# A change to a kernel

A Trainium2 kernel in raw Bass. Each change is traced through the code before it is run; then its result is given, and at the end why.

## The reference

~~~python
import numpy as np
import jax
import jax.numpy as jnp
def _softmax(x, axis=-1):
    return jax.nn.softmax(x, axis=axis)
def _gelu(x):
    return jax.nn.gelu(x, approximate=True)
def _silu(x):
    return jax.nn.silu(x)
def _sigmoid(x):
    return jax.nn.sigmoid(x)
def _layernorm(x, axis=-1, eps=1e-05):
    m = jnp.mean(x, axis=axis, keepdims=True)
    v = jnp.var(x, axis=axis, keepdims=True)
    return (x - m) / jnp.sqrt(v + eps)
def _scatter_add(tgt, idx, src, axis=0):
    return tgt.at[idx].add(src)
def _segment_sum(src, seg, n):
    return jax.ops.segment_sum(src, seg, n)
kernel_name = 'mk_gnn_preln_d1_gnn_r8_57709c'
def setup_inputs(seed: int=0):
    np.random.seed(seed)
    _w = jnp.asarray
    def _rec_inputs():
        import jax
        import jax.numpy as jnp
        _gk = jax.random.key(seed)
        x = -0.0003713 + 1 * jax.random.normal(jax.random.fold_in(_gk, 1), (12500, 128), jnp.float32)
        src = jax.random.randint(jax.random.fold_in(_gk, 2), (200000,), 0, 12500, jnp.int32)
        dst = jax.random.randint(jax.random.fold_in(_gk, 3), (200000,), 0, 12500, jnp.int32)
        _o = jnp.argsort(dst, stable=True)
        src = src[_o]
        dst = dst[_o]
        return (x, src, dst)
    x, src, dst = _rec_inputs()
    def _L0_gnn_setup():
        import jax, jax.numpy as jnp
        import numpy as np
        N, E, D, H = (12500, 75000, 128, 512)
        key = jax.random.key(seed)
        ks = jax.random.split(key, 9)
        s = 0.05
        return {'z': jax.random.normal(ks[0], (N, D), dtype=jnp.float32), 'edge_index': jax.random.randint(ks[1], (2, E), 0, N, dtype=jnp.int64), 'Wg': jax.random.normal(ks[2], (D, D), dtype=jnp.float32) * s, 'Ws': jax.random.normal(ks[3], (D, D), dtype=jnp.float32) * s, 'bg': jnp.zeros((D,), dtype=jnp.float32), 'W1': jax.random.normal(ks[4], (D, H), dtype=jnp.float32) * s, 'b1': jnp.zeros((H,), dtype=jnp.float32), 'W2': jax.random.normal(ks[5], (H, H), dtype=jnp.float32) * s, 'b2': jnp.zeros((H,), dtype=jnp.float32), 'W3': jax.random.normal(ks[6], (H, D), dtype=jnp.float32) * s, 'b3': jnp.zeros((D,), dtype=jnp.float32)}
    _L0_gnn_all = _L0_gnn_setup()
    _L0_gnn_in = {k: v for k, v in _L0_gnn_all.items() if k in ('Wg', 'Ws', 'bg', 'W1', 'b1', 'W2', 'b2', 'W3', 'b3')}
    del _L0_gnn_all
    return {'x': x, 'src': src, 'dst': dst, 'L0_gnn_Wg': _L0_gnn_in['Wg'], 'L0_gnn_Ws': _L0_gnn_in['Ws'], 'L0_gnn_bg': _L0_gnn_in['bg'], 'L0_gnn_W1': _L0_gnn_in['W1'], 'L0_gnn_b1': _L0_gnn_in['b1'], 'L0_gnn_W2': _L0_gnn_in['W2'], 'L0_gnn_b2': _L0_gnn_in['b2'], 'L0_gnn_W3': _L0_gnn_in['W3'], 'L0_gnn_b3': _L0_gnn_in['b3']}
def reference(x, src, dst, L0_gnn_Wg, L0_gnn_Ws, L0_gnn_bg, L0_gnn_W1, L0_gnn_b1, L0_gnn_W2, L0_gnn_b2, L0_gnn_W3, L0_gnn_b3):
    import jax
    import jax.numpy as jnp
    def _L0_gnn_ref(z, edge_index, Wg, Ws, bg, W1, b1, W2, b2, W3, b3):
        import jax, jax.numpy as jnp
        import numpy as np
        N, E, D, H = (12500, 75000, 128, 512)
        src, dst = (edge_index[0], edge_index[1])
        n = z.shape[0]
        msgs = z[src]
        agg = jax.ops.segment_sum(msgs, dst, num_segments=n)
        deg = jax.ops.segment_sum(jnp.ones((src.shape[0],), z.dtype), dst, num_segments=n)
        agg = agg / jnp.maximum(deg, 1.0)[:, None]
        h = jax.nn.relu(agg @ Wg + z @ Ws + bg)
        h = jnp.tanh(h @ W1 + b1)
        h = jnp.tanh(h @ W2 + b2)
        return h @ W3 + b3
    edge_index = jnp.stack([src, dst])
    h = jnp.maximum(_layernorm(x, axis=-1), 0.0)
    x = x + _L0_gnn_ref(h, edge_index, L0_gnn_Wg, L0_gnn_Ws, L0_gnn_bg, L0_gnn_W1, L0_gnn_b1, L0_gnn_W2, L0_gnn_b2, L0_gnn_W3, L0_gnn_b3)
    return x
_drawn_inputs = setup_inputs
def setup_inputs(seed=0):
    import zlib
    import numpy as np
    out = dict(_drawn_inputs(seed))
    spreads = {'L0_gnn_bg': (0.0, 0.1),
     'L0_gnn_b1': (0.0, 0.1),
     'L0_gnn_b2': (0.0, 0.1),
     'L0_gnn_b3': (0.0, 0.1)}
    factors = {}
    for name, (base, spread) in spreads.items():
        noise = np.random.default_rng([zlib.crc32(name.encode()), seed]).standard_normal(out[name].shape)
        drawn = base * np.exp(spread * noise) if base else spread * noise
        out[name] = jnp.asarray(drawn.astype(out[name].dtype))
    for name, factor in factors.items():
        out[name] = (out[name] * factor).astype(out[name].dtype)
    return out
~~~

## The kernel

This version passes the check below. Parts that the changes do not touch are left out, as marked.

~~~python
from contextlib import ExitStack
import numpy as np
import concourse.bass as bass
from concourse import mybir
ALU = mybir.AluOpType
ACT = mybir.ActivationFunctionType
AX = mybir.AxisListType
F32 = mybir.dt.float32
F16 = mybir.dt.float16
I32 = mybir.dt.int32
P = 128
ROWS = 16
DVE_ROWS = 4
GT = 8
RG = 8
RING = RG * GT
RW = 258
RAWG = 8
OWN = 4
BLK = 256
SUB = 128
W = 19
REACH = 21
PB = 32
PERIOD_STEPS = (4, 4, 2, 4, 4, 2, 4, 2, 4, 4, 2, 4, 2, 4, 2, 4, 4)
UT = 36
UCH = 4
CT = UT // UCH
PIECE = 6
# ... lines 30 to 38 stand in the diff
MIXED_TILES = {3: 4, 4: W}
def at(eng, sem, value):
    if not isinstance(value, int) or value > 0:
        eng.wait_ge(sem, value)
def wait_alone(eng, sem, value, passed):
    eng.wait_ge(sem, value)
    eng.sem_inc(passed)
def gnn_program(nc, x, src, dst, Wg, Ws, bg, W1, b1, W2, b2, W3, b3, out):
    N, D = x.shape
    E = src.shape[0]
    H = W1.shape[1]
    HC = H // P
    NT = BLK // P
    TILES = -(-E // P)
    BLOCKS = -(-N // BLK)
    SUBS = BLOCKS * NT
    UNITS = BLOCKS - PB
    STEPS = PB * NT
    GROUPS = 2 * STEPS + 1
# ... lines 58 to 62 left out
    IC = -(-TILES // P)
# ... lines 64 to 66 left out
    TB = -(-IC // 4)
    PAD_FROM = FULLQ // 32 * 32
    RAWT = RAWG * GT
    OFF = 2 * N
# ... lines 71 to 76 stand in the diff
    UT0 = PB * BLK * E // (N * P) - 20
    UC = IC * P - UT0
# ... lines 79 to 83 left out
    def window_first(s):
        return 16 * s - 16
    def is_unit(m):
        return m >= PB
    PERIODS, ORDER = [], [0, 1, 2]
    for n, count in enumerate(PERIOD_STEPS):
        s0 = PERIODS[-1][0][-1] + 1 if PERIODS else 8
        blocks = [s0 // 2 - 1] + [PB + n - 1] * (n > 0) + [s0 // 2] * (count == 4)
# ... lines 92 to 95 left out
    PLACE = {m: k for k, m in enumerate(ORDER)}
    assert sorted(ORDER) == list(range(BLOCKS))
    with ExitStack() as ctx:
        def sb(name, shape, dt):
            return ctx.enter_context(nc.sbuf_tensor(name, shape, dt))
        def sem(name):
            return ctx.enter_context(nc.semaphore(name))
        table = nc.dram_tensor("h_table", (N, 2 * D), F16, kind="Internal").ap()
# ... lines 104 to 116 left out
        iota = sb("iota", [P, BLK], F32)
# ... lines 118 to 121 left out
        base_tab = sb("base_tab", [P, SUBS], F32)
        first_row = sb("first_row", [1, SUBS], F32)
        iota16 = sb("iota16", [P, P], F16)
# ... lines 125 to 131 stand in the diff
        ring = sb("ring", [P, RING * RW], F16)
        ring_tiles = ring[:].rearrange("p (t w) -> p t w", w=RW)
# ... lines 134 to 137 left out
        idx_all = sb("idx_all", [P, IC * P], I32)
        dst_all = sb("dst_all", [P, IC * P], F32)
# ... lines 140 to 142 left out
        reach_row = dense[0:1, 2 * GT * P:2 * GT * P + SUBS]
# ... lines 144 to 150 stand in the diff
        weight = sb("weight", [P, 2], F32)
# ... lines 152 to 156 left out
        mean_rows = sb("mean_rows", [P, MEAN_BUFS + NT, D], F32)
        group_all = sb("group_all", [P, UC], F16)
# ... lines 159 to 165 stand in the diff
        general = sb("general", [1, 1], I32)
        xin = sb("xin", [P, CHUNKS * ROWS + RR, D], F32)
# ... lines 168 to 189 stand in the diff
        split = [arena[:, k * SPLIT:(k + 1) * SPLIT].bitcast(I32) for k in range(8)]
        A_EARLY = 2 * RAWG * GT * D
# ... lines 192 to 213 left out
        banks = ctx.enter_context(nc.psum_tensor("banks", [P, 8, 512], F32))
# ... lines 215 to 224 left out
        l3_ps = [banks[:, 4 + c % 2, (c // 2) * BLK:(c // 2 + 1) * BLK] for c in range(HC)]
        raw_rel_ps = banks[:, 7, 0:2 * GT].rearrange("p (b t) -> p b t", b=2)
# ... lines 227 to 234 stand in the diff
        qT_ps = banks[:, 7, P:2 * P]
        turn_ps = [banks[:, b, :] for b in (4, 5, 6, 7, 0, 1, 2, 3)]
# ... lines 237 to 250 left out
        iota_ready = sem("iota_ready")
        consts_ready = sem("consts_ready")
        turned = sem("turned")
        idx_turned = sem("idx_turned")
# ... lines 255 to 266 left out
        raw_in = [sem(f"raw_in{s}") for s in range(RAWG)]
# ... lines 268 to 273 left out
        dve_scaled = sem("dve_scaled")
# ... lines 275 to 281 stand in the diff
        raw_rel_held = sem("raw_rel_held")
# ... lines 283 to 285 left out
        base_made = sem("base_made")
        split_done = sem("split_done")
        unit_placed = sem("unit_placed")
        hits_ready = sem("hits_ready")
        group_count_ready = sem("group_count_ready")
# ... lines 291 to 297 stand in the diff
        q_done = sem("q_done")
# ... lines 299 to 304 left out
        wide_ready = sem("wide_ready")
# ... lines 306 to 313 left out
        seg_done = sem("seg_done")
# ... lines 315 to 340 left out
        gen_idx_ready = sem("gen_idx_ready")
# ... lines 342 to 407 left out
        def _(sp):
# ... lines 409 to 486 left out
            with sp.If(repeat):
                again_over_blocks(sp, again)
                sp.wait_ge(out_in, 2 * 16 * NT * BLOCKS)
        @block.gpsimd
        def _(pool):
            nc.gpsimd.memset(ident[:], 0.0).then_inc(ident_zero, 1)
            pool.wait_ge(ident_zero, 1)
            nc.gpsimd.affine_select(out=ident[:], in_=ident[:], compare_op=ALU.not_equal, fill=1.0, base=0,
                                    pattern=[[-1, P]], channel_multiplier=1).then_inc(ident_ready, 1)
            nc.gpsimd.iota(iota[:], pattern=[[1, BLK]], base=0, channel_multiplier=0,
                           allow_small_or_imprecise_dtypes=True).then_inc(iota_ready, 1)
            pool.wait_ge(ident_ready, 1)
# ... lines 499 to 505 stand in the diff
            pool.wait_ge(raw_idx_in, 16)
            for g in range(RAWG):
                for j in range(GT):
                    nc.gpsimd.indirect_dma_start(
                        out=raw_rows(g)[:, j, :], out_offset=None, in_=x,
                        in_offset=bass.IndirectOffsetOnAxis(ap=raw_idx[:, g, j:j + 1], axis=0),
# ... lines 512 to 540 stand in the diff
                    over_all_tiles(pool, m, gather_tile)
                    wait_alone(pool, gen_seg, (m + 1) * TILES, issuing)
                    pool.inc_swdge_sem([gen_gathered], [16 * TILES], mode="sub")
        @block.tensor
        def _(pe):
            pe.wait_ge(ident_ready, 1)
            for b in range(2 * TB):
                k, c0 = b // TB, b % TB * 4
                pe.wait_ge(stage_cast, k + 1)
                for c in range(c0, min(c0 + 4, IC)):
                    mm = nc.tensor.transpose(turn_ps[b][:, (c - c0) * P:(c - c0 + 1) * P],
# ... lines 552 to 600 left out
            def turn_own(slot):
                for t in range(NT):
                    for half in range(2):
                        mm = nc.tensor.matmul(own_ps[:, t * P:(t + 1) * P], tblk[:, slot, t, half * D:(half + 1) * D],
                                              ident16[:], start=(half == 0), stop=(half == 1))
                return mm
            def turn_rows(k, slot, use, means, mean_count, buf):
                at(pe, pre_ready, k)
                pe.wait_ge(tblk_in[slot], 16 * NT * use)
                turn_own(slot)
                pe.wait_ge(means, mean_count)
                for t in range(NT):
                    mm = nc.tensor.transpose(mean_ps[:, t * P:(t + 1) * P], mean_rows[:, buf + t, :], ident[:])
                mm.then_inc(pre_turned, 1)
            def turn(k):
                slot, use = slot_use(k)
                turn_rows(k, slot, use, *mean_of(ORDER[k]))
# ... lines 618 to 625 stand in the diff
                pe.wait_ge(oh_rank_ready, UCH * n + c + 1)
                for t in range(CT):
                    mm = nc.tensor.matmul(q_ps, oh_rank[:, c % 2, t],
                                          oh_pay[:, c * CT + t].rearrange("p k g -> p (k g)"),
                                          start=(c == 0 and t == 0), stop=(c == UCH - 1 and t == CT - 1))
                mm.then_inc(q_done, 1)
# ... lines 632 to 686 left out
            def layer3(m, k, beside=None):
                w = width(m)
                for c in range(HC):
                    for q in range(HC):
                        if c == 0 and q % 2 == 0:
                            pe.wait_ge(h2_ready, HC * k + q + 2)
                        if c >= 2 and q == 0:
                            pe.wait_ge(h3_ready, HC * k + c - 1)
                        mm = nc.tensor.matmul(l3_ps[c][:, 0:w], w2[:, q, c * P:(c + 1) * P], h2T[:, q, 0:w],
                                              start=(q == 0), stop=(q == HC - 1))
                        if q == HC - 1:
                            mm.then_inc(l3_done, 1)
                        if beside:
                            beside(HC * c + q)
# ... lines 701 to 751 left out
            def period(n):
# ... lines 753 to 779 left out
                if len(steps) == 4:
# ... lines 781 to 798 left out
                    lead = None
                    def beside_third(slot):
                        nonlocal lead
                        if slot == 3:
                            lead = begin_sums(steps[3])
                        if slot >= 4:
                            sum_tiles(steps[3], lead, some(W, 12, slot - 4))
# ... lines 806 to 814 stand in the diff
                turn_out(kt)
# ... lines 816 to 819 left out
            pe.wait_ge(dst_turned, TB)
# ... lines 821 to 867 left out
        def _(act):
# ... lines 869 to 961 left out
            def take_pairs(n, pairs):
                for pr in pairs:
                    act.wait_ge(pair_done, PAIRS * n + pr + 1)
                    if pr == 0:
                        at(act, sum_done, NP * n)
                    wide_of = min(2, HI - 2 * pr)
# ... lines 968 to 973 stand in the diff
                nc.scalar.copy(q_sb[:, 0:2 * HI], q_ps).then_inc(q_ready, 1)
            def take_codes(n):
                act.wait_ge(qT_done, n + 1)
                at(act, codes_out, 16 * n)
                nc.scalar.copy(qlT[:], qT_ps).then_inc(qlT_ready, 1)
            def period(n):
                _steps, blocks = PERIODS[n]
# ... lines 981 to 986 left out
# ... lines 987 to 992 stand in the diff
                    pr += count
                third = blocks[-1] if len(blocks) == 3 or not n else None
                if n:
                    unit = blocks[1]
# ... lines 997 to 1017 left out
                take_rows(PLACE[PERIODS[n + 1][1][0]])
            first_layers(0, 0)
# ... lines 1020 to 1025 stand in the diff
            take_q(0)
# ... lines 1027 to 1052 left out
        def _(dve):
# ... lines 1054 to 1093 left out
            def norm_low(c):
# ... lines 1095 to 1097 left out
                nc.vector.scalar_tensor_tensor(out=tab[0:p, c * ROWS:c * ROWS + rows, D:2 * D],
                                               in0=hval[0:p, s, 0:rows, 0:D],
                                               scalar=0.0, in1=tab[0:p, c * ROWS:c * ROWS + rows, 0:D],
                                               op0=ALU.max, op1=ALU.subtract).then_inc(pair_ready, 1)
            def take_idx():
                for q in range(TB):
                    n = min(4, IC - 4 * q)
                    dve.wait_ge(turned, q + 1)
                    nc.vector.tensor_copy(idx_by_chunk[:, 4 * q:4 * q + n],
                                          turn_ps[q][:, 0:n * P].rearrange("p (c q) -> p c q", c=n)).then_inc(idx_turned, 1)
# ... lines 1108 to 1135 stand in the diff
            def take_leads():
# ... lines 1137 to 1139 left out
                nc.vector.tensor_scalar(unit_reach[:], begun_ps[:, STEPS:SUBS:NT], float(1 + UT0), 0.0,
                                        ALU.subtract, ALU.max).then_inc(reach_ready, 1)
                dve.wait_ge(reach_ready, 2)
                nc.vector.tensor_scalar(unit_row[:], unit_reach[:], float(UC - UT), None, ALU.min
                                        ).then_inc(lead_ready, 1)
# ... lines 1145 to 1150 stand in the diff
                nc.vector.tensor_scalar(high, sources, 11, 3, ALU.logical_shift_right, ALU.logical_shift_left)
# ... lines 1152 to 1168 left out
            def make_raw_onehot(i):
# ... lines 1170 to 1176 left out
                nc.vector.tensor_tensor(raw_onehot[:, b], iota[:, 0:P].unsqueeze(1).to_broadcast([P, GT, P]),
                                        raw_rel_ps[:, b].unsqueeze(2).to_broadcast([P, GT, P]),
                                        ALU.is_equal).then_inc(raw_onehot_ready, 1)
            def spread_onehot(s, q, n, dsts):
                b = q % 2
                held = (early_rel_ps if s < FIRST + 2 else rel_ps)[:, b, 0:n]
                at(dve, onehot_ready, s - 4)
                nc.vector.tensor_scalar(held, dsts, base_tab[:, s:s + 1], None, ALU.subtract).then_inc(rel_held, 1)
                dve.wait_ge(rel_held, s - 2)
                nc.vector.tensor_tensor(onehot[:, b, 0:n], iota16[:].unsqueeze(1).to_broadcast([P, n, P]),
                                        held.unsqueeze(2).to_broadcast([P, n, P]), ALU.is_equal
                                        ).then_inc(onehot_ready, 1)
# ... lines 1189 to 1197 stand in the diff
                raw_sum, raw_number = sums[:, RAW_AT:RAW_AT + D], sums[:, RAW_AT + D:RAW_AT + D + 1]
                high, low, number = sums[:, 0:D], sums[:, D:2 * D], sums[:, 2 * D:2 * D + 1]
                if s in MIXED_TILES:
                    dve.wait_ge(seg_done, s - 2)
# ... lines 1202 to 1205 left out
                if s in MIXED_TILES:
                    nc.vector.tensor_tensor(counts[:, s:s + 1], number, raw_count[:], ALU.add).then_inc(weight_ready, 1)
# ... lines 1208 to 1229 left out
            def finish(s):
# ... lines 1231 to 1236 left out
                dve.wait_ge(weight_ready, FIRST + s + 1)
# ... lines 1238 to 1241 left out
                dve.wait_ge(high_part_ready, s - 2)
# ... lines 1243 to 1303 stand in the diff
                if p < WSLOTS:
                    at(dve, sum_done, NP * (n - 1) + WSLOTS + p + 1)
                elif p < NP + WSLOTS:
                    dve.wait_ge(pair_done, PAIRS * n + -(-PIECES[p - WSLOTS][1] // 2))
                else:
                    dve.wait_ge(sum_done, NP * n + p - WSLOTS - NP + 1)
            def match_codes(n, pieces):
                for p in pieces:
                    lo, hi = PIECES[p]
                    if p == 0:
                        dve.wait_ge(codes_in, 16 * (n + 1))
                    take_wide(n, p)
                    for j in range(2):
                        ins = nc.vector.tensor_scalar(wide_l[:, p % WSLOTS, 0:hi - lo, j, :],
                                                      codes[:, lo * P:hi * P].rearrange("p (g w) -> p g w", w=P),
                                                      code_ptr[:, j:j + 1], None, ALU.is_equal)
                    ins.then_inc(wide_ready, 1)
            def match_nodes(n, pieces):
                for p in pieces:
                    lo, hi = PIECES[p]
                    take_wide(n, NP + p)
                    for g in range(lo, hi):
                        ins = nc.vector.tensor_scalar(wide[:, (NP + p) % WSLOTS, g - lo], node16[:], qd[:, g:g + 1], None,
                                                      ALU.is_equal)
                    ins.then_inc(wide_ready, 1)
# ... lines 1329 to 1360 left out
            def residual(k):
                slot, use = slot_use(k)
                dve.wait_ge(xblk_in[slot], 16 * NT * use)
                add_residual(k, slot)
            def add_residual(k, slot):
                dve.wait_ge(l4_done, k + 1)
# ... lines 1367 to 1375 stand in the diff
            def period(n):
                steps, blocks = PERIODS[n]
                last = n == UNITS - 1
                k = PLACE[blocks[0]]
                if not last:
                    place_edges(n + 1)
# ... lines 1382 to 1419 stand in the diff
                norm_stats(c + 1)
# ... lines 1421 to 1460 left out
            raw_finish(4)
# ... lines 1462 to 1476 stand in the diff
            residual(1)
# ... lines 1478 to 1485 left out
            dve.wait_ge(unit_mean_done, NT * UNITS)
            dve.wait_ge(mean_done, STEPS)
            nc.vector.tensor_reduce(total[:], counts[:], AX.X, ALU.add).then_inc(total_ready, 1)
            residual(LAST_UNIT)
            dve.wait_ge(verdict_turned, 1)
            nc.vector.tensor_scalar(general[:], verdict_ps, float(E), None, ALU.not_equal).then_inc(general_ready, 1)
# ... lines 1492 to 1498 stand in the diff
                    wait_alone(dve, gen_seg, n, dve_passed)
                def general_block(m, k):
# ... lines 1501 to 1506 left out
                    dve.wait_ge(gen_xblk_in, 16 * NT * (m + 1))
# ... lines 1508 to 1524 left out
~~~

## The check

Each version is built for the chip and then run in the instruction-level simulator with its race detector on. The run must end, and the outputs must be finite and agree with the reference within bounds. A version can fail by a data race, a semaphore race, a deadlock, NaN or inf, wrong values, a read of memory that it has not written, or a refusal by the build. The simulator fills memory that was never written with NaN and refuses most reads of bytes that still belong to an earlier tile.

## Change 1, to the kernel above

~~~diff
--- before.py
+++ after.py
@@ -30,9 +30,10 @@
 WIDEST = 7
 WSLOTS = 4
 PAIRS_BETWEEN = (1, 1, 2, 1, 1, 2, 1, 2, 1, 1, 2, 1, 1, 2, 1, 2)
-ARENA = 29268
+ARENA = 29638
 RAW_AT = 264
 SCALE = 1024.0
+FAR = 32.0
 EPS = 1e-5
 RAW_STEPS = ((0, 1, 2), (1, 2, 3, 4), (3, 4, 5, 6), (5, 6, 7), (7,))
 RAW_PAIRS = [(s, g) for s, groups in enumerate(RAW_STEPS) for g in groups]
@@ -71,6 +72,7 @@
     FIRST = len(RAW_STEPS)
     MEAN_BUFS = 4
     HI = 8 * CHUNKS + 1
+    HG = HI + HI % 2
     PAIRS = -(-HI // 2)
     PIECES = [(a, a + PIECE if a + WIDEST < HI else HI) for a in range(0, HI - 1, PIECE)]
     NP = len(PIECES)
@@ -125,7 +127,6 @@
         node16 = sb("node16", [P, BLK], F16)
         code_ptr = sb("code_ptr", [P, 2], F32)
         before16 = sb("before16", [P, P], F16)
-        upto16 = sb("upto16", [P, P], F16)
         eps = sb("eps", [P, 1], F32)
         primed = sb("primed", [P, 1], F32)
         dense = sb("dense", [P, (2 * HC + 3) * BLK + NT * D], F32)
@@ -144,7 +145,7 @@
         lead_row = sb("lead_row", [1, SUBS], I32)
         unit_reach = sb("unit_reach", [1, UNITS], F32)
         unit_row = sb("unit_row", [1, UNITS], I32)
-        idx_slot = sb("idx_slot", [P, RG // 2, 2 * GT], I32)
+        general_idx = sb("general_idx", [P, 1], I32)
         counts = sb("counts", [P, SUBS], F32)
         total = sb("total", [P, 1], F32)
         raw_count = sb("raw_count", [P, 1], F32)
@@ -159,7 +160,9 @@
         code_all = sb("code_all", [P, UC], F16)
         inside = sb("inside", [P, UT], F32)
         outside = sb("outside", [P, UT], F32)
-        group_count = sb("group_count", [P, HI + 1], F16)
+        earlier_sum = outside
+        group16 = sb("group16", [P, 2 * UT], F16)
+        carry16 = sb("carry16", [P, HG], F16)
         q_sb = sb("q_sb", [P, P], F32)
         qd = sb("qd", [P, HI], F32)
         qlT = sb("qlT", [P, P], F16)
@@ -168,22 +171,24 @@
         tab = xin[:].bitcast(F16)
         arena = sb("arena", [P, ARENA], F16)
         A_LB = HI * RW
-        GW = UT + 1
-        A_SCAN = A_LB + HI * GW
-        A_PAY = A_SCAN + HI * GW
+        A_COUNT = A_LB + UT * HG
+        A_EARLIER = A_COUNT + UT // 2 * HG
+        A_PAY = A_EARLIER + UT * UT
         A_OHR = A_PAY + 2 * UT * HI
         A_W = A_OHR + 2 * CT * P
         unit_msgs = arena[:, 0:A_LB].rearrange("p (g w) -> p g w", w=RW)
         codes = arena[:, A_LB:A_LB + HI * P]
-        hits_row = arena[:, A_LB:A_SCAN]
-        hits = hits_row.rearrange("p (g t) -> p g t", t=GW)
-        places_row = arena[:, A_SCAN:A_PAY]
-        places = places_row.rearrange("p (g t) -> p g t", t=GW)
+        hits = arena[:, A_LB:A_COUNT].rearrange("p (t g) -> p t g", g=HG)
+        group_count = arena[:, A_COUNT:A_EARLIER].rearrange("p (t g) -> p t g", g=HG)
+        earlier = arena[:, A_EARLIER:A_PAY].rearrange("p (d t) -> p d t", t=UT)
         oh_pay = arena[:, A_PAY:A_OHR].rearrange("p (t k g) -> p t k g", k=2, g=HI)
+        group_of = group16[:, UT:2 * UT]
+        group_before = bass.AP(tensor=group_of.tensor, offset=0, ap=[group_of.ap[0], [1, UT], [1, UT]])
         oh_rank = arena[:, A_OHR:A_W].rearrange("p (b t w) -> p b t w", b=2, t=CT)
         wide = arena[:, A_W:A_W + WSLOTS * WIDEST * BLK].rearrange("p (s g d) -> p s g d", s=WSLOTS, d=BLK)
         wide_l = arena[:, A_W:A_W + WSLOTS * WIDEST * BLK].rearrange("p (s g j w) -> p s g j w", s=WSLOTS, g=WIDEST, j=2)
-        assert HI * P <= A_OHR - A_LB and HI * GW <= 3 * PIECE * P and 2 * HI * GW <= 5 * PIECE * P
+        assert HI * P <= A_OHR - A_LB and A_EARLIER - A_LB <= 4 * PIECE * P and A_PAY - A_LB <= 6 * PIECE * P
+        assert HG % 2 == 0 and UT % 4 == 0 and HI <= HG
         raw = arena[:, 0:2 * RAWG * GT * D].bitcast(F32).rearrange("p (g j d) -> p g j d", g=RAWG, j=GT)
         hval = arena[:, A_OHR:A_OHR + 4 * ROWS * (D + 2)].bitcast(F32).rearrange("p (s r d) -> p s r d", s=2, r=ROWS)
         SPLIT = 2 * UC
@@ -227,8 +232,8 @@
         unit_ps = [banks[:, 6 + b, :] for b in range(2)]
         place_ps = banks[:, 1, 0:3 * UT].rearrange("p (k t) -> p k t", k=3)
         rank_ps = banks[:, 1, 3 * UT:4 * UT]
-        zero_ps = banks[:, 1, 4 * UT:4 * UT + 1]
-        rel_ps = banks[:, 1, 5 * UT:5 * UT + 2 * W].rearrange("p (b j) -> p b j", b=2)
+        iota_ps = banks[:, 1, 6 * UT + 2 * W:6 * UT + 2 * W + HG]
+        rel_ps = banks[:, 1, 6 * UT:6 * UT + 2 * W].rearrange("p (b j) -> p b j", b=2)
         early_rel_ps = banks[:, 7, 2 * GT:2 * GT + 2 * W].rearrange("p (b j) -> p b j", b=2)
         carry_ps = banks[:, 2, 512 - HI:512]
         q_ps = banks[:, 7, 0:2 * HI]
@@ -275,7 +280,6 @@
         high_ready = sem("high_ready")
         pair_ready = sem("pair_ready")
         table_in = [sem(f"table_in{s}") for s in range(2)]
-        idx_ready = sem("idx_ready")
         issuing = sem("issuing")
         dve_passed = sem("dve_passed")
         gathered = [sem(f"gathered{s}") for s in range(RG)]
@@ -291,7 +295,8 @@
         carry_done = sem("carry_done")
         carry_taken = sem("carry_taken")
         oh_pay_ready = sem("oh_pay_ready")
-        scanned = sem("scanned")
+        halves_counted = sem("halves_counted")
+        earlier_ready = sem("earlier_ready")
         picked_ready = sem("picked_ready")
         rank_ready = sem("rank_ready")
         oh_rank_ready = sem("oh_rank_ready")
@@ -499,7 +504,9 @@
             nc.gpsimd.tensor_copy(ident16[:], ident[:]).then_inc(ident_ready, 1)
             nc.gpsimd.iota(threshold[:], pattern=[[0, 1]], base=0, channel_multiplier=SUB,
                            allow_small_or_imprecise_dtypes=True).then_inc(iota_ready, 1)
-            nc.gpsimd.iota(base_tab[:], pattern=[[SUB, SUBS]], base=0, channel_multiplier=0,
+            nc.gpsimd.iota(base_tab[:, 0:STEPS], pattern=[[SUB, STEPS]], base=0, channel_multiplier=0,
+                           allow_small_or_imprecise_dtypes=True).then_inc(iota_ready, 1)
+            nc.gpsimd.iota(base_tab[:, STEPS:SUBS], pattern=[[SUB, SUBS - STEPS]], base=STEPS * SUB - 1, channel_multiplier=0,
                            allow_small_or_imprecise_dtypes=True).then_inc(iota_ready, 1)
             nc.gpsimd.iota(first_row[:], pattern=[[16, SUBS]], base=-15, channel_multiplier=0,
                            allow_small_or_imprecise_dtypes=True).then_inc(iota_ready, 1)
@@ -512,29 +519,26 @@
                     ).then_inc(raw_in[g], 16)
             table_whole(pool)
             pool.wait_ge(turned, 2 * TB)
-            def gather_group(g, k):
+            pool.wait_ge(idx_turned, TB)
+            def gather_group(g):
                 for j in range(GT):
                     nc.gpsimd.indirect_dma_start(
-                        out=ring_tiles[:, k * GT + j, 0:2 * D], out_offset=None, in_=table,
-                        in_offset=bass.IndirectOffsetOnAxis(ap=idx_slot[:, k // 2, k % 2 * GT + j:k % 2 * GT + j + 1], axis=0),
-                    ).then_inc(gathered[k], 16)
-            def gather_pair(pair, k):
-                wait_alone(pool, idx_ready, pair - RAWG // 2 + 1, issuing)
-                gather_group(2 * pair, k)
-                gather_group(2 * pair + 1, k + 1)
-            with pool.Fori(1, GROUPS // RG) as i:
-                for k in range(0, RG, 2):
-                    gather_pair(i * (RG // 2) + k // 2, k)
-            for pair in range(GROUPS // RG * (RG // 2), GROUPS // 2):
-                gather_pair(pair, 2 * pair % RG)
-            wait_alone(pool, idx_ready, GROUPS // 2 - RAWG // 2 + 1, issuing)
-            gather_group(GROUPS - 1, (GROUPS - 1) % RG)
+                        out=ring_tiles[:, g % RG * GT + j, 0:2 * D], out_offset=None, in_=table,
+                        in_offset=bass.IndirectOffsetOnAxis(ap=idx_all[:, g * GT + j:g * GT + j + 1], axis=0),
+                    ).then_inc(gathered[g % RG], 16)
+            for pair in range(RAWG // 2, GROUPS // 2):
+                if pair >= RAWG:
+                    wait_alone(pool, seg_done, pair - 5, issuing)
+                gather_group(2 * pair)
+                gather_group(2 * pair + 1)
+            wait_alone(pool, seg_done, GROUPS // 2 - 5, issuing)
+            gather_group(GROUPS - 1)
             with pool.If(is_general(pool)):
                 def gather_tile(t, n):
                     wait_alone(pool, gen_idx_ready, n, issuing)
                     nc.gpsimd.indirect_dma_start(
                         out=ring_tiles[:, 0, 0:2 * D], out_offset=None, in_=table,
-                        in_offset=bass.IndirectOffsetOnAxis(ap=idx_slot[:, 0, 0:1], axis=0),
+                        in_offset=bass.IndirectOffsetOnAxis(ap=general_idx[:, 0:1], axis=0),
                     ).then_inc(gen_gathered, 16)
                 with pool.Fori(0, BLOCKS) as m:
                     pool.sem_inc(gen_counting)
@@ -618,8 +622,9 @@
             def carry_groups(n):
                 pe.wait_ge(group_count_ready, n + 1)
                 pe.wait_ge(oblk_ready, PLACE[PERIODS[n - 1][1][0]] if n else 1)
-                nc.tensor.matmul(carry_ps, before16[:], group_count[:, 1:HI + 1], start=True, stop=False)
-                nc.tensor.matmul(carry_ps, upto16[:], group_count[:, 0:HI], start=False, stop=True).then_inc(carry_done, 1)
+                for t in range(UT // 4):
+                    mm = nc.tensor.matmul(carry_ps, before16[:], group_count[:, t, 0:HI], start=(t == 0), stop=(t == UT // 4 - 1))
+                mm.then_inc(carry_done, 1)
             def place_chunk(n, c):
                 if c == 0:
                     at(pe, pair_taken, PAIRS * n)
@@ -806,9 +811,11 @@
                     layer3(third, kt, beside_third)
                 else:
                     kt = k + 1
-                    layer3(unit, kt)
-                    place_chunk(n + 1, 0)
-                    place_chunk(n + 1, 1)
+                    def beside_short(slot):
+                        if slot == 9:
+                            place_chunk(n + 1, 0)
+                            place_chunk(n + 1, 1)
+                    layer3(unit, kt, beside_short)
                 layer4(kt)
                 place_chunk(n + 1, 2)
                 place_chunk(n + 1, 3)
@@ -968,6 +975,10 @@
                     nc.scalar.copy(unit_msgs[:, 2 * pr:2 * pr + wide_of, 0:2 * D],
                                    unit_ps[pr % 2][:, 0:wide_of * 2 * D].rearrange("p (g d) -> p g d", d=2 * D)
                                    ).then_inc(pair_taken, 1)
+            def take_carry(n):
+                act.wait_ge(carry_done, n + 1)
+                at(act, picked_ready, 2 * n)
+                nc.scalar.copy(carry16[:, 0:HI], carry_ps).then_inc(carry_taken, 1)
             def take_q(n):
                 act.wait_ge(q_done, UCH * (n + 1))
                 at(act, qd_held, n)
@@ -987,6 +998,8 @@
                 for slot, count in enumerate(PAIRS_BETWEEN):
                     if slot % HC == HC - 1:
                         after_layer3(first, k, [slot // HC])
+                    if slot == 9 and n < UNITS - 1:
+                        take_carry(n + 1)
                     if slot == HC * HC - 1 and n:
                         take_rows(k + 1)
                     take_pairs(n, range(pr, pr + count))
@@ -1020,6 +1033,7 @@
             after_layer3(0, 0)
             take_out(0)
             first_layers(1, 1)
+            take_carry(0)
             after_layer3(1, 1)
             take_out(1)
             take_rows(2)
@@ -1108,28 +1122,25 @@
                 dve.wait_ge(idx_turned, TB)
                 dve.wait_ge(raw_idx_in, 16)
                 nc.vector.tensor_copy(idx_all[:, 0:RAWT], raw_idx.rearrange("p g j -> p (g j)"))
-                for pair in range(RAWG // 2, RAWG):
-                    nc.vector.tensor_copy(idx_slot[:, pair % (RG // 2)], idx_all[:, pair * 2 * GT:(pair + 1) * 2 * GT]
-                                          ).then_inc(idx_ready, 1)
             def count_ring():
                 dve.wait_ge(turned, 2 * TB)
                 nc.vector.memset(ring_tiles[:, :, 2 * D:2 * D + 1], 1.0)
             def make_bases():
-                dve.wait_ge(iota_ready, 4)
+                dve.wait_ge(iota_ready, 5)
                 nc.vector.tensor_copy(iota16[:], iota[:, 0:P])
                 nc.vector.tensor_scalar(node16[:], iota[:], 1.0, None, ALU.add)
                 nc.vector.tensor_scalar(code_ptr[:, 0:1], threshold[:], 1.0 / SUB, 1.0, ALU.mult, ALU.add
                                         ).then_inc(base_made, 1)
                 dve.wait_ge(base_made, 1)
                 nc.vector.tensor_scalar(code_ptr[:, 1:2], code_ptr[:, 0:1], float(P), None, ALU.add)
-                nc.vector.memset(group_count[:, 0:1], 0.0)
-                nc.vector.tensor_scalar(upto16[:], node16[:, 0:P], code_ptr[:, 0:1], -1.0, ALU.is_ge, ALU.mult)
+                nc.vector.memset(group16[:, 0:UT], -1.0)
+                nc.vector.memset(carry16[:], 0.0)
                 nc.vector.tensor_scalar(before16[:], node16[:, 0:P], code_ptr[:, 0:1], None, ALU.is_gt
                                         ).then_inc(base_made, 1)
                 dve.wait_ge(base_made, 2)
             def take_windows():
                 dve.wait_ge(first_spread, 1)
-                dve.wait_ge(iota_ready, 4)
+                dve.wait_ge(iota_ready, 5)
                 nc.vector.tensor_scalar(mask, first_ps, threshold[:, 0:1], None, ALU.is_lt).then_inc(mask_ready, 1)
                 dve.wait_ge(mask_ready, 1)
                 nc.vector.tensor_reduce(begun[:], mask, AX.X, ALU.add).then_inc(begun_ready, 1)
@@ -1145,6 +1156,8 @@
                 nc.vector.tensor_scalar(lead_row[:], reach_row, 0.0, float(REACH), ALU.max, ALU.min
                                         ).then_inc(lead_ready, 1)
                 dve.wait_ge(lead_ready, 2)
+                read_lead(FIRST)
+                read_unit_lead(0)
             def split_sources():
                 sources = idx_all[:, UT0:UT0 + UC]
                 high, row, late, half, tenth, odd, part, code = split
@@ -1189,9 +1202,15 @@
             def make_mixed_onehot(s):
                 n = MIXED_TILES[s]
                 spread_onehot(s, s % 4, n, dst_all[:, RAWT:RAWT + n])
+            leads, unit_leads = {}, {}
+            def read_lead(s):
+                leads[s] = dve.value_load(lead_row[0:1, s:s + 1], min_val=0, max_val=REACH)
+            def read_unit_lead(n):
+                unit_leads[n] = dve.value_load(unit_row[0:1, n:n + 1], min_val=0, max_val=UC - UT)
             def make_onehot(s):
-                lead = dve.value_load(lead_row[0:1, s:s + 1], min_val=0, max_val=REACH)
-                spread_onehot(s, s % 4, W, dst_all[:, bass.ds(lead + window_first(s), W)])
+                spread_onehot(s, s % 4, W, dst_all[:, bass.ds(leads[s] + window_first(s), W)])
+                if s + 1 < STEPS:
+                    read_lead(s + 1)
             def raw_finish(s):
                 b = s % 2
                 sums = seg_ps[b]
@@ -1243,61 +1262,75 @@
                 dve.wait_ge(pre_turned, PLACE[(s - MEAN_BUFS) // NT] + 1)
                 nc.vector.scalar_tensor_tensor(out=mean_rows[:, s % MEAN_BUFS], in0=low, scalar=sub_share[:, b:b + 1],
                                                in1=high_part[:, b], op0=ALU.mult, op1=ALU.add).then_inc(mean_done, 1)
-            def fill_idx(pair, slot):
-                nc.vector.tensor_copy(idx_slot[:, slot], idx_all[:, bass.ds(pair * 2 * GT, 2 * GT)]).then_inc(idx_ready, 1)
             def place_edges(n):
-                lead = dve.value_load(unit_row[0:1, n:n + 1], min_val=0, max_val=UC - UT)
+                lead = unit_leads[n]
                 at(dve, wide_ready, 2 * NP * (n - 1) + WSLOTS)
                 at(dve, oh_rank_ready, UCH * n)
                 nc.vector.tensor_copy(place_ps[:, 1], code_all[:, bass.ds(lead, UT)])
                 nc.vector.tensor_scalar(place_ps[:, 2], dst_all[:, bass.ds(lead + UT0, UT)],
-                                        base_tab[:, (n + PB) * NT:(n + PB) * NT + 1], 1.0, ALU.subtract, ALU.add
+                                        base_tab[:, (n + PB) * NT:(n + PB) * NT + 1], -FAR, ALU.subtract, ALU.max
                                         ).then_inc(unit_placed, 1)
                 dve.wait_ge(unit_placed, 4 * n + 1)
                 nc.vector.tensor_scalar(inside[:], place_ps[:, 2], 1.0, float(BLK), ALU.max, ALU.min
                                         ).then_inc(unit_placed, 1)
                 dve.wait_ge(unit_placed, 4 * n + 2)
-                nc.vector.tensor_tensor(outside[:], place_ps[:, 2], inside[:], ALU.subtract).then_inc(unit_placed, 1)
+                nc.vector.scalar_tensor_tensor(out=outside[:], in0=place_ps[:, 2], scalar=float(BLK) + FAR, in1=inside[:],
+                                               op0=ALU.min, op1=ALU.subtract).then_inc(unit_placed, 1)
                 dve.wait_ge(unit_placed, 4 * n + 3)
-                nc.vector.scalar_tensor_tensor(out=place_ps[:, 0], in0=outside[:], scalar=512.0,
+                nc.vector.scalar_tensor_tensor(out=group_of, in0=outside[:], scalar=512.0,
                                                in1=group_all[:, bass.ds(lead, UT)], op0=ALU.mult, op1=ALU.add
                                                ).then_inc(unit_placed, 1)
                 dve.wait_ge(unit_placed, 4 * n + 4)
-                nc.vector.tensor_tensor(hits[:, :, 1:GW], iota16[:, 0:HI].unsqueeze(2).to_broadcast([P, HI, UT]),
-                                        place_ps[:, 0].unsqueeze(1).to_broadcast([P, HI, UT]), ALU.is_equal
-                                        ).then_inc(hits_ready, 1)
+                nc.vector.tensor_tensor(hits, iota_ps.unsqueeze(1).to_broadcast([P, UT, HG]),
+                                        group_of.unsqueeze(2).to_broadcast([P, UT, HG]), ALU.is_equal).then_inc(hits_ready, 1)
+                if n + 1 < UNITS:
+                    read_unit_lead(n + 1)
                 dve.wait_ge(hits_ready, n + 1)
             def count_groups(n):
+                half, quarter = UT // 2, UT // 4
                 at(dve, carry_done, n)
-                with nc.allow_low_precision(reason="counts of at most UT edges are exact in float16"):
-                    nc.vector.tensor_reduce(group_count[:, 1:HI + 1], hits[:, :, 1:GW], AX.X, ALU.add
-                                            ).then_inc(group_count_ready, 1)
+                nc.vector.tensor_tensor(group_count, hits[:, 0:half], hits[:, half:UT], ALU.add).then_inc(halves_counted, 1)
+                dve.wait_ge(halves_counted, n + 1)
+                nc.vector.tensor_tensor(group_count[:, 0:quarter], group_count[:, 0:quarter], group_count[:, quarter:half], ALU.add
+                                        ).then_inc(group_count_ready, 1)
+            def count_earlier(n):
+                half, quarter = UT // 2, UT // 4
+                at(dve, wide_ready, 2 * NP * (n - 1) + WSLOTS + 2)
+                nc.vector.tensor_tensor(earlier, group_of.unsqueeze(1).to_broadcast([P, UT, UT]), group_before, ALU.is_equal
+                                        ).then_inc(earlier_ready, 1)
+                dve.wait_ge(earlier_ready, 4 * n + 1)
+                nc.vector.tensor_tensor(earlier[:, 0:half], earlier[:, 0:half], earlier[:, half:UT], ALU.add
+                                        ).then_inc(earlier_ready, 1)
+                dve.wait_ge(earlier_ready, 4 * n + 2)
+                nc.vector.tensor_tensor(earlier[:, 0:quarter], earlier[:, 0:quarter], earlier[:, quarter:half], ALU.add
+                                        ).then_inc(earlier_ready, 1)
+                dve.wait_ge(earlier_ready, 4 * n + 3)
+                nc.vector.tensor_reduce(earlier_sum[:], earlier[:, 0:quarter].rearrange("p d t -> p t d"), AX.X, ALU.add
+                                        ).then_inc(earlier_ready, 1)
             def load_edges(n):
                 at(dve, wide_ready, 2 * NP * (n - 1) + NP)
                 for k in range(2):
-                    ins = nc.vector.tensor_tensor(oh_pay[:, :, k].rearrange("p t g -> p g t"), hits[:, :, 1:GW],
-                                                  place_ps[:, 1 + k].unsqueeze(1).to_broadcast([P, HI, UT]), ALU.mult)
+                    ins = nc.vector.tensor_tensor(oh_pay[:, :, k], hits[:, :, 0:HI],
+                                                  place_ps[:, 1 + k].unsqueeze(2).to_broadcast([P, UT, HI]), ALU.mult)
                 ins.then_inc(oh_pay_ready, 1)
-            def take_carry(n):
-                dve.wait_ge(carry_done, n + 1)
-                nc.vector.tensor_copy(hits[:, :, 0:1], carry_ps.unsqueeze(2)).then_inc(carry_taken, 1)
-            def scan_places(n):
+                dve.wait_ge(oh_pay_ready, n + 1)
+            def rank_edges(n):
                 dve.wait_ge(carry_taken, n + 1)
-                at(dve, wide_ready, 2 * NP * (n - 1) + NP)
-                nc.vector.tensor_tensor_scan(places_row, zero_ps.to_broadcast([P, HI * GW]), hits_row, 0.0, ALU.add, ALU.add
-                                             ).then_inc(scanned, 1)
-            def rank_edges(n):
-                dve.wait_ge(scanned, n + 1)
-                nc.vector.tensor_tensor(places[:, :, 1:GW], places[:, :, 1:GW], hits[:, :, 1:GW], ALU.mult
+                nc.vector.tensor_tensor(hits, hits, carry16[:].unsqueeze(1).to_broadcast([P, UT, HG]), ALU.mult
                                         ).then_inc(picked_ready, 1)
-                dve.wait_ge(picked_ready, n + 1)
-                nc.vector.tensor_reduce(rank_ps, places[:, :, 1:GW].rearrange("p g t -> p t g"), AX.X, ALU.add
-                                        ).then_inc(rank_ready, 1)
-                dve.wait_ge(rank_ready, n + 1)
+                dve.wait_ge(picked_ready, 2 * n + 1)
+                nc.vector.tensor_tensor(hits[:, :, 0:HG // 2], hits[:, :, 0:HG // 2], hits[:, :, HG // 2:HG], ALU.add
+                                        ).then_inc(picked_ready, 1)
+                dve.wait_ge(picked_ready, 2 * n + 2)
+                nc.vector.tensor_reduce(rank_ps, hits[:, :, 0:HG // 2], AX.X, ALU.add).then_inc(rank_ready, 1)
+                dve.wait_ge(rank_ready, 2 * n + 1)
+                dve.wait_ge(earlier_ready, 4 * n + 4)
+                nc.vector.tensor_tensor(rank_ps, rank_ps, earlier_sum[:], ALU.add).then_inc(rank_ready, 1)
+                dve.wait_ge(rank_ready, 2 * n + 2)
             def spread_ranks(n, chunks):
                 for c in chunks:
                     at(dve, q_done, UCH * n + max(c - 1, 0))
-                    nc.vector.tensor_tensor(oh_rank[:, c % 2], node16[:, 0:P].unsqueeze(1).to_broadcast([P, CT, P]),
+                    nc.vector.tensor_tensor(oh_rank[:, c % 2], iota16[:].unsqueeze(1).to_broadcast([P, CT, P]),
                                             rank_ps[:, c * CT:(c + 1) * CT].unsqueeze(2).to_broadcast([P, CT, P]),
                                             ALU.is_equal).then_inc(oh_rank_ready, 1)
             def take_wide(n, p):
@@ -1367,9 +1400,6 @@
                 at(dve, out_in, 16 * NT * k)
                 nc.vector.tensor_tensor(oblk[:], out_ps, xblk[:, slot], ALU.add).then_inc(oblk_ready, 1)
             def step(s):
-                dve.wait_ge(seg_done, s - 2)
-                if 2 * (s + 3) < GROUPS:
-                    fill_idx(s + 3, (s + 3) % 4)
                 finish(s)
                 if s + 2 < STEPS:
                     make_onehot(s + 2)
@@ -1382,38 +1412,46 @@
                 match_codes(n, [4])
                 if not last:
                     count_groups(n + 1)
-                match_codes(n, [5, 6])
+                match_codes(n, [5])
+                if not last:
+                    count_earlier(n + 1)
+                match_codes(n, [6])
                 step(steps[0])
                 match_codes(n, [7])
-                if not last:
-                    take_carry(n + 1)
-                    load_edges(n + 1)
-                    scan_places(n + 1)
-                match_nodes(n, [0, 1])
-                residual(k)
-                step(steps[1])
-                match_nodes(n, [2, 3])
                 if last:
+                    match_nodes(n, [0, 1])
+                    residual(k)
+                    step(steps[1])
+                    match_nodes(n, [2, 3])
                     residual(k + 1)
                     step(steps[2])
                     match_nodes(n, [4, 5, 6, 7])
                     finish_unit(n)
                     residual(k + 2)
                     return
+                load_edges(n + 1)
                 rank_edges(n + 1)
                 spread_ranks(n + 1, range(2))
+                residual(k)
+                step(steps[1])
+                match_nodes(n, [0, 1])
                 if len(steps) == 4:
+                    match_nodes(n, [2, 3])
                     if n:
                         residual(k + 1)
                     step(steps[2])
-                spread_ranks(n + 1, range(2, UCH))
-                if len(steps) == 4:
+                    spread_ranks(n + 1, range(2, UCH))
                     step(steps[3])
-                residual(PLACE[blocks[-1]])
+                    residual(PLACE[blocks[-1]])
+                else:
+                    spread_ranks(n + 1, range(2, UCH))
+                    residual(PLACE[blocks[-1]])
+                    match_nodes(n, [2, 3])
                 match_nodes(n, [4, 5, 6, 7])
                 take_nodes(n + 1)
+                match_codes(n + 1, range(WSLOTS - 1))
                 finish_unit(n)
-                match_codes(n + 1, range(WSLOTS))
+                match_codes(n + 1, [WSLOTS - 1])
             norm_stats(0)
             norm_shift(0)
             for c in range(TC):
@@ -1462,15 +1500,14 @@
             make_onehot(6)
             split_sources()
             nc.vector.memset(unit_msgs[:, :, 2 * D:2 * D + 1], 1.0).then_inc(base_made, 1)
-            nc.vector.memset(zero_ps, 0.0).then_inc(base_made, 1)
+            nc.vector.tensor_copy(iota_ps, iota[:, 0:HG]).then_inc(base_made, 1)
             dve.wait_ge(base_made, 4)
             step(5)
             residual(0)
             place_edges(0)
             count_groups(0)
+            count_earlier(0)
             load_edges(0)
-            take_carry(0)
-            scan_places(0)
             rank_edges(0)
             spread_ranks(0, range(2))
             step(6)
@@ -1492,7 +1529,7 @@
             residual(LAST_POOL)
             with dve.If(is_general(dve)):
                 def spread_tile(t, n):
-                    nc.vector.tensor_copy(idx_slot[:, 0, 0:1], idx_all[:, bass.ds(t, 1)]).then_inc(gen_idx_ready, 1)
+                    nc.vector.tensor_copy(general_idx[:, 0:1], idx_all[:, bass.ds(t, 1)]).then_inc(gen_idx_ready, 1)
                     nc.vector.tensor_scalar(onehot[:, 0, 0:NT, :].rearrange("p t w -> p (t w)"), iota[:],
                                             dst_all[:, bass.ds(t, 1)], None, ALU.is_equal
                                             ).then_inc(gen_onehot, 1)
~~~

### Trace

1. The diff in order.
 - Constants: `ARENA` 29638, new `FAR`, new `HG`.
 - SBUF: `upto16`, `idx_slot` and the old `group_count` go. `general_idx`, `group16` and `carry16` come. `earlier_sum` is `outside`.
 - Arena: `hits` becomes [t, g]; `group_count` and `earlier` replace the scan.
 - PSUM bank 1: `zero_ps` goes, `rel_ps` moves, `iota_ps` comes.
 - Semaphores: `idx_ready` and `scanned` go; `halves_counted` and `earlier_ready` come.
 - Pool: `base_tab` is made by two iotas; gathers index `idx_all` and wait on `seg_done`.
 - PE: nine carry matmuls; chunks 0 and 1 move beside a layer 3.
 - ACT: takes the carry.
 - DVE: leads read ahead, new ranking, `step` loses its wait, new order in `period`.

2. Arena. The old and new `A_PAY` differ by 370, the `ARENA` growth, when HI = 49 and HG = 50. `A_LB` = 49*258 = 12642, `A_COUNT` = 14442, `A_EARLIER` = 15342, `A_PAY` = 16638, `A_OHR` = 20166, `A_W` = 22470, and 22470 + 7168 = 29638 exactly. The asserts give 6272 <= 7524, 2700 <= 3072 and 3996 <= 4608. Net SBUF growth is a few hundred bytes, and the whole total cannot be formed.

3. Aliasing with `codes`. `place_edges(n+1)` and `count_groups` write 2700 elements, under pieces 0 to 3 of `codes`. `at(dve, wide_ready, 2 * NP * (n - 1) + WSLOTS)` waits for those four. `earlier` reaches 3996, under pieces 0 to 5, and waits for `WSLOTS + 2`. `load_edges` waits for all eight. For unit 0 these waits vanish; `split` ends at 16*660 = 10560, below `A_LB`. The next codes depend on q, which depends on the ranks, so they arrive after these reads.

4. The shifted view. `group_before` reads `group16[d + t]`, at most index 70 of 72. Does it count an edge against itself? With d <= 35 the index into `group_of` is t - (36 - d), at most t - 1. Indices below 36 hold -1.0 from `make_bases`, so every byte is written. For t = 0 all are -1; for t = 35 exactly edges 0 to 34 appear. The folds 36 to 18 to 9 and the final reduce are exact.

5. Values outside the block. The unit columns of `base_tab` are 256*(n+32) - 1, so the subtraction gives dst - base + 1 as before. Clamps bound `outside` to -33..32, and times 512 it fits float16. A group of 0..48 plus a nonzero multiple of 512 matches neither 0..49 nor -1. An outside edge now has a nonzero or zero rank that can match `iota16`; is it placed? Its `oh_pay` row is hits times payload, zero, and `load_edges` runs before `hits` is multiplied. Harmless.

6. Rank. `before16[k, m]` is m > k, so the carry counts earlier partitions exclusively. Adding the earlier count gives a zero-based rank, and `spread_ranks` now compares with zero-based `iota16`. Nine matmuls over `group_count[:, t, 0:HI]` sum the folded tiles. Column 49 of `carry16` stays at its memset zero. Each product has one nonzero entry per edge. Reductions write float32.

7. Operand legality. The comparisons with `iota_ps`, `rank_ps` and `place_ps` have one PSUM input each, as the Trainium skill's PSUM page requires of VectorE. PSUM writes are float32. `iota_ps` ends at 216 + 38 + 50 = 304 of 512 columns; it is copied before `dve.wait_ge(base_made, 4)`, and the count of four still comes from the same number of increments. Whether hidden bank 1 views reach columns 218 to 304 is not printed.

8. DVE chain. `halves_counted` reaches n+1, then `group_count_ready`. `earlier_ready` reaches 4n+1, +2, +3, and 4n+4 is waited in `rank_edges`. `picked_ready` and `rank_ready` count two per unit and are waited as 2n+1 and 2n+2. `outside` is overwritten by `earlier_sum` only after `unit_placed` 4n+4, and the next write follows `rank_ready` 2n+2. `oh_pay_ready` is now waited before `hits` changes. Each closes.

9. ACT carry. `take_carry` waits `carry_done`, and `picked_ready` 2n protects the previous `carry16`. Could ACT's read collide in bank 2 with later PE output? It stands before `after_layer3` of c = 2 and c = 3, so before the later output on ACT's FIFO. The `carry16` memset precedes `group_count_ready` on the VectorE queue, which the Trainium skill calls strict FIFO.

10. Can ACT stall at slot 9? It has taken 15 pairs by then. PE can reach pair 14 and needs only c = 0 and c = 1 of h3 for slots 8 and 12. `carry_groups(n+1)` needs the counts DVE makes after piece 4, which needs 3 pairs. No cycle arises if PE issues the carry by slot 10, before that slot's pairs; that call is in omitted lines.

11. Pool. `idx_turned` TB = 4 covers all transposed indices; the later DVE copy into `idx_all[:, 0:64]` is disjoint from the first gather at index 64. For pair 8 the wait is `seg_done` 3, step 5 finished. Old `fill_idx(8)` came in step 5 behind `seg_done` 3. The last wait is 64 - 5 = 59, as step 61 gave. Groups 8 to 127 and then 128 are issued once each.

12. The wait lost from `step`. `onehot` for s+2 overwrites the buffer of step s, so order is needed. `finish` keeps `dve.wait_ge(high_part_ready, s - 2)`, made from step s's sums. What `finish` reads in its first omitted lines is not printed, so a `seg_done` wait there cannot be confirmed.

13. Iotas and leads. Five increments, and both printed waits now say 5. `read_lead(5)` and `read_unit_lead(0)` follow `lead_ready` 2; `make_onehot(5)` then reads 6, and each later call reads the next, stopping at 64. Every dictionary entry exists before use.

14. New `period` order. Node pieces 0 and 1 now come after `residual(k)` and `step(steps[1])`, and in short periods pieces 2 and 3 after the third residual. Does PE need those pieces sooner? Chunks 0 and 1 need the ranks and `oh_pay`, which DVE makes earlier. The sums of node pieces are in omitted PE lines, so a cycle is possible but not shown.

15. Every printed hazard closes. The riskiest new access is ACT's read of `carry_ps` into `carry16`, closed by `at(act, picked_ready, 2 * n)` and `carry_done`. What remains is a possible deadlock from the reordering, then a race in `finish`; neither follows from a printed line. The forecast is a pass.

Verdict before the run: it passes the check (chance of passing: 66 in 100).

### Result

The version passed the check. It also gave the right result on a Trainium2 chip.

## Why change 1 passed

A near version produced NaN or inf:

~~~text
NonfiniteError: group16 has 54400 nonfinite elements, 23.61111111111111%
~~~

From that version to this one (the hunks that bear on the fault; 2 others are left out):

~~~diff
--- before.py
+++ after.py
@@ -34,4 +34,5 @@
 RAW_AT = 264
 SCALE = 1024.0
+FAR = 32.0
 EPS = 1e-5
 RAW_STEPS = ((0, 1, 2), (1, 2, 3, 4), (3, 4, 5, 6), (5, 6, 7), (7,))
@@ -504,5 +505,7 @@
             nc.gpsimd.iota(threshold[:], pattern=[[0, 1]], base=0, channel_multiplier=SUB,
                            allow_small_or_imprecise_dtypes=True).then_inc(iota_ready, 1)
-            nc.gpsimd.iota(base_tab[:], pattern=[[SUB, SUBS]], base=0, channel_multiplier=0,
+            nc.gpsimd.iota(base_tab[:, 0:STEPS], pattern=[[SUB, STEPS]], base=0, channel_multiplier=0,
+                           allow_small_or_imprecise_dtypes=True).then_inc(iota_ready, 1)
+            nc.gpsimd.iota(base_tab[:, STEPS:SUBS], pattern=[[SUB, SUBS - STEPS]], base=STEPS * SUB - 1, channel_multiplier=0,
                            allow_small_or_imprecise_dtypes=True).then_inc(iota_ready, 1)
             nc.gpsimd.iota(first_row[:], pattern=[[16, SUBS]], base=-15, channel_multiplier=0,
@@ -1266,5 +1269,5 @@
                 nc.vector.tensor_copy(place_ps[:, 1], code_all[:, bass.ds(lead, UT)])
                 nc.vector.tensor_scalar(place_ps[:, 2], dst_all[:, bass.ds(lead + UT0, UT)],
-                                        base_tab[:, (n + PB) * NT:(n + PB) * NT + 1], 1.0, ALU.subtract, ALU.add
+                                        base_tab[:, (n + PB) * NT:(n + PB) * NT + 1], -FAR, ALU.subtract, ALU.max
                                         ).then_inc(unit_placed, 1)
                 dve.wait_ge(unit_placed, 4 * n + 1)
@@ -1272,5 +1275,6 @@
                                         ).then_inc(unit_placed, 1)
                 dve.wait_ge(unit_placed, 4 * n + 2)
-                nc.vector.tensor_tensor(outside[:], place_ps[:, 2], inside[:], ALU.subtract).then_inc(unit_placed, 1)
+                nc.vector.scalar_tensor_tensor(out=outside[:], in0=place_ps[:, 2], scalar=float(BLK) + FAR, in1=inside[:],
+                                               op0=ALU.min, op1=ALU.subtract).then_inc(unit_placed, 1)
                 dve.wait_ge(unit_placed, 4 * n + 3)
                 nc.vector.scalar_tensor_tensor(out=group_of, in0=outside[:], scalar=512.0,
~~~

The easiest place to break is the float16 write of `group_of`, which takes `in0=outside[:], scalar=512.0` and adds the group. `group16` is F16 and its largest finite value is 65504, so any edge with |outside| of 129 or more overflows whatever its group (129 * 512 - 48 = 66000). The near version left `outside` unbounded: it was the place less the place clamped to 1..256, while `dst_all` was only shifted. Its message names `group16`, the buffer of that write. `group16` holds only 128 * 72 = 9216 elements, so the 54400 fits a count over `group_of` as it is broadcast for `hits`: 23.6111% of 128 * 36 * 50 = 230400, which is 1088 edges seen 50 times each. Which edges overflowed is not shown; padding or far destinations are likely.

The passing version bounds both sides. `-FAR, ALU.subtract, ALU.max` keeps the place at -32 or above. `scalar=float(BLK) + FAR` with `op0=ALU.min` keeps it at 288 or below. So `outside` lies in -33..32, and at most 33 * 512 = 16896 reaches float16.

The `max` takes the second operation slot that held the `+ 1`, so the +1 moves into the unit columns through `base=STEPS * SUB - 1`. Places inside the block stay 1..256, and an outside edge still lies at least 512 - 48 = 464 from zero, so it matches no group. The rule comes from the code's dtype and the message.

The trace in hindsight. The forecast was right. Step 5 decided it: it derives -33..32 and notes that times 512 this fits float16, the overflow the near version met. Step 15 instead calls the `carry_ps` read the riskiest access.

Step 6 is false in "Each product has one nonzero entry per edge": there is at most one, and none for an outside edge or where the carry is 0. The sum is unaffected.

Step 14 is false in "after the third residual": a short period has two blocks and two residuals, and node pieces 2 and 3 follow the second, `residual(PLACE[blocks[-1]])`. The forecast does not rest on it.

The recounted sums agree: 29638, 370, 3996, 10560, 304, 59.

Steps 7, 10, 12 and 14 leave open points on omitted lines (bank 1 views, the `carry_groups` call, the start of `finish`, the node sums). The pass shows none failed in the simulator, and the chip result was right.

To carry over. When a value goes into a float16 buffer after a large multiplier, bound its input on both sides and compute the largest product against 65504, including edges that are later discarded.
